# A change to a kernel

A Trainium2 kernel in raw Bass. Each change is traced through the code before it is run; then its result is given, and at the end why.

## The inputs

From the reference program:

~~~python
kernel_name = 'mk_xattn_ffn_d1_seqx_r2_62bb82'
~~~

The reference program's inputs, by name, type and shape:

~~~text
x: float32 [2, 2048, 512]
ctx_1024: float32 [2, 128, 512]
L0_xattn_Wq: float32 [512, 512]
L0_xattn_Wkv: float32 [512, 1024]
L0_ffn_w_gate: float32 [1536, 512]
L0_ffn_w_up: float32 [1536, 512]
L0_ffn_w_down: float32 [512, 1536]
~~~

## The kernel

This version passes the check below. Parts that the changes do not touch are left out, as marked.

~~~python
from contextlib import ExitStack
import concourse.bass as bass
from concourse import mybir
P = 128
B, S, D = 2, 2048, 512
KV = 128
I = 1536
T = B * S
EPS = 1e-5
QMAX = 32767.0
TINY = 1e-12
BLK = 32
NG = T // 512
TI = 4
KC = D // P
OC = I // P
UPG = OC // 2
NU = NG * UPG
GPB = NG // B
UW = 1024
NBLK = OC * D // BLK
SCALE = float(D) ** -0.5
ROUND = 12582912.0
PV_LAG = TI + 3
X2_LAG = PV_LAG + 1
# ... lines 26 to 33 stand in the diff
def low_count(c):
    return W_ORDER.index(c) + 1
WTOP = 2048.0
H_ODD = TI * (NG // 2)
H_EVEN = TI * (NG // 2 - 1)
KEPT = 23
SHELF = (8, 9, 10, 11, 12, 13, 14, 22, 23, 2, 3, 4, 5, 6, 7, 1, 15, 16, 17, 18, 19, 20, 21)
BENCH = (0, 1, 2, 3, 0, 1, 2, 3, 4, 5, 0, 1, 2, 3, 4, 5, 6, 7, 0, 1, 2, 3, 4, 5, 8)
PARKED = 16
BACK = (9, 6, 7, 0, 1, 2, 3, 4, 5, 8, 10, 11, 9, 6, 7, 0)
TURN = tuple(range(10)) + tuple(range(39, 48)) + tuple(range(10, 39))
A_UNITS = 32
B_UNIT = 33
STAY = 42
HOLD = (1, 2, 3, 4, 5, 8, 0, 6, 7, 9, 10, 11, 12, 13, 14, 15)
N_LD = 8
def tile_of(i):
    return STAY + i if i < 6 else i - 6
def half_of(q):
    return q if q < 2 else 2 * SHELF[(q - 2) // 2] + q % 2
HALF = {tile_of(TURN[q]): half_of(q) for q in range(NU)}
WHOLE = (3, 4, 5, 6)
SPLIT = (7, 0, 1, 2)
# ... lines 57 to 72 left out
    after, part_of, part_after, ring = {}, {t: 28 + t for t in range(4)}, {}, []
# ... lines 74 to 91 left out
AX = mybir.AxisListType
RMAX = bass.bass_isa.ReduceOp.max
def need(eng, sem, value):
    if isinstance(value, int) and value <= 0:
        return
    eng.wait_ge(sem, value)
def build(nc, x, ctx_in, wq_in, wkv_in, wg_in, wu_in, wd_in, out):
# ... lines 99 to 107 left out
    with ExitStack() as stack:
        def sem(name):
            return stack.enter_context(nc.semaphore(name))
        big = stack.enter_context(nc.sbuf_tensor("big", [P, 51200], F32))
        small = stack.enter_context(nc.sbuf_tensor("small", [P, 1840], F32))
        ps = stack.enter_context(nc.psum_tensor("ps", [P, 8, 512], F32))
        def part(start, words):
            return big[:, start:start + words]
        def cut(start, words):
            return small[:, start:start + words]
        X = part(0, 16384).rearrange("p (g i d) -> p g i d", g=NG, i=TI)
# ... lines 119 to 128 left out
        wd_prep = part(HT0 + 2048, 6144).bitcast(F16).rearrange("p (l c n) -> p l c n", l=2, c=OC)
# ... lines 130 to 135 left out
        WN = part(38912, 6144)
        U0 = 45056
        WU = part(U0, 6144).bitcast(F16).rearrange("p (l k o) -> p l k o", l=2, k=KC)
        WD = part(U0, 6144).bitcast(F16).rearrange("p (l c n) -> p l c n", l=2, c=OC)
# ... lines 140 to 155 left out
        s_int = cut(0, 1024).bitcast(U16).rearrange("p (s w) -> p s w", s=2)
# ... lines 157 to 174 left out
        def d1_stage(m):
            return x2_in[:, 0] if m >= 2 * (len(SPLIT) - 1) else cut(0, UW)
# ... lines 177 to 190 left out
        sign_in = cut(0, 1536).bitcast(I16).rearrange("p (s w) -> p s w", s=3)
        bn = cut(0, 192).rearrange("p (n s) -> p n s", n=32)
        ve = cut(256, 32)
        rs1 = cut(288, 32)
        nmax = cut(320, 32)
        rsum = cut(352, 32)
        rinv = cut(384, 32)
        negm = cut(416, 32)
        xsum = cut(192, 32)
        ssq = cut(224, 32)
        rs2 = cut(448, 32)
        ve1 = cut(1504, 32)
        smax = cut(480, 32)
        mv = cut(1800, 16).rearrange("p (n s) -> p n s", n=8)
        wmean = cut(1816, 4)
        half = cut(512, 32)
        bmax = cut(544, 192)
        binv = cut(736, 192)
        bscl = cut(928, 192)
        ident = cut(1120, 128)
        squares = cut(1248, 256).bitcast(mybir.dt.bfloat16)
        hcol = cut(1544, NG * TI // 2 + 2)
        gcol = cut(1544, 48)
        ucol = cut(1592, 48)
        scol = cut(1640, 2)
        ocol = cut(1688, 2 + NS)
        sc = cut(1736, 64)
        names = ("hmx hall gmx gall umx uall smx sall omx oall wmx0 wall0 wmx1 wall1 wmx2 wall2 "
# ... lines 219 to 224 stand in the diff
        wn_ld = {m: sem(f"wn_ld{m}") for m in (1, 2)}
        consts = sem("consts")
        pro_mm, pro_ev, pro_c = sem("pro_mm"), sem("pro_ev"), sem("pro_c")
        ve1_d, rs1_d = sem("ve1_d"), sem("rs1_d")
        xt_mm, xt_ev, sc_mm, nmax_d, exp_d = sem("xt_mm"), sem("xt_ev"), sem("sc_mm"), sem("nmax_d"), sem("exp_d")
        smax_d, rinv_d, late_d = sem("smax_d"), sem("rinv_d"), sem("late_d")
        pt_mm, pt_ev, av_mm, x2_d_s = sem("pt_mm"), sem("pt_ev"), sem("av_mm"), sem("x2_done")
        bn1_d, mv1_d, negm_d, ssq_d, ve2_d, rs2_d, h2_d = (sem(n) for n in
                                                           ("bn1_d", "mv1_d", "negm_d", "ssq_d", "ve2_d", "rs2_d", "h2_d"))
        ht_mm, ht_ev, hcol_d, x2_st = sem("ht_mm"), sem("ht_ev"), sem("hcol_d"), sem("x2_st")
        w_blk, w_inv, w_rnd, w_deq = sem("w_blk"), sem("w_inv"), sem("w_rnd"), sem("w_deq")
        wt_mm, wt_hi, wt_lo, wd_st = sem("wt_mm"), sem("wt_hi"), sem("wt_lo"), sem("wd_st")
        wu_turned, wd_turned = sem("wu_turned"), sem("wd_turned")
        wd_ld = [sem(f"wd_ld{r}") for r in range(UPG)]
        link = sem("link")
        col_max, col_all = sem("col_max"), sem("col_all")
        xinv_d, hq_d, hhi_d, hlo_d = sem("xinv_d"), sem("hq_d"), sem("hhi_d"), sem("hlo_d")
        g_mm, g_ev, g_mx = sem("g_mm"), sem("g_ev"), sem("g_mx")
        g_st = [sem("g_st0"), sem("g_st1")]
        u_mm, u_ev, u_mx = sem("u_mm"), sem("u_ev"), sem("u_mx")
        u_st = [sem("u_st0"), sem("u_st1")]
        sign_ev = sem("sign_ev")
# ... lines 247 to 279 left out
        def held_stored(eng, n):
            eng.wait_ge(held(n), 16 if n >= STAY + 4 else 16 * (PARKED // 4) + 16)
        def h_turned(eng, g):
            eng.wait_ge((wd_turned, wu_turned)[g % 2], 16 * TI * ((g + 1) // 2))
        def slot_free(eng, c):
            eng.wait_ge(o_mx, c + 1)
            if c % 2 == 0:
                eng.wait_ge(ph_d, c // 2 + 1)
        def d1_stored(eng, m):
            eng.wait_ge(d1_st, 16 * m + 16)
        @block.sync
        def _(sp):
            sp.dma_start(ctx_sb, ctx_in.rearrange("b s d -> s b d")).then_inc(ctx_ld, 16)
            sp.dma_start(wq, wq_in.rearrange("(k p) n -> p k n", p=P)).then_inc(wq_ld, 16)
            sp.dma_start(wkv[:, :, 0:D], wkv_in.rearrange("(k p) n -> p k n", p=P)[:, :, 0:D]).then_inc(wk_ld, 16)
            sp.dma_start(wkv[:, :, D:2 * D], wkv_in.rearrange("(k p) n -> p k n", p=P)[:, :, D:2 * D]).then_inc(wv_ld, 16)
            for g in range(NG):
                sp.dma_start(X[:, g].rearrange("p i d -> p (i d)"), x_v[g // GPB, g % GPB]).then_inc(x_ld[g], 16)
                if 1 <= g < 3:
                    g = g - 1
                    c = slice(g * OC // 2, (g + 1) * OC // 2)
                    sp.dma_start(WN.rearrange("p (c d) -> p c d", c=OC)[:, c],
                                 wg_in.rearrange("(c p) d -> p c d", p=P)[:, c]).then_inc(wg_ld[g], 16)
# ... lines 303 to 311 stand in the diff
            def turn_down_weights(l, h):
                sp.dma_start(wd_prep[:, l, :, h * P:(h + 1) * P], W_NAT[:, l, h * I:(h + 1) * I],
                             transpose=True).then_inc(wd_turned, 16)
            def turn_half(u):
                g = u // 2 + 1
                turned = hx[:, g % 2].rearrange("p (k i t) -> p k i t", k=KC, i=TI)
                if u % 2 == 0:
                    sp.wait_ge(hq_d, KC + g)
                    need(sp, hlo_d, KC + g - 2 if g > 2 else 0)
                for i in range(u % 2 * 2, u % 2 * 2 + 2):
                    sp.dma_start(turned[:, :, i], hq[:, g % 2, i * D:(i + 1) * D],
# ... lines 323 to 328 stand in the diff
                    if g == 6 and 2 <= n:
                        sp.wait_ge(wt_lo, 2 * OC + 3 * n - 3)
                        turn_down_weights(0, n - 2)
                        turn_down_weights(1, n - 2)
                    sp.wait_ge(g_ev, g * UPG + n + 1)
                    sp.dma_start(gate_d[g * UPG + n], gate_out[:, n % 2]).then_inc(g_st[n % 2], 16)
                    sp.wait_ge(sign_ev, g * UPG + n + 1)
                    sp.dma_start(sign_d[g * UPG + n], (sign_early if g < 3 else sign_late)[:, n % 2]).then_inc(sign_st[n % 2], 16)
                    if g * UPG + n < 2 * (NG - 1):
                        turn_half(g * UPG + n)
            for g in range(4):
                park_gate(g)
            sp.wait_ge(wt_lo, 2 * OC)
            sp.dma_start(WN.rearrange("p (h n) -> p h n", h=KC),
                         wd_in.rearrange("(h p) n -> p h n", p=P)).then_inc(wn_ld[2], 16)
            for g in range(4, NG - 1):
                park_gate(g)
            sp.wait_ge(wd_turned, 16 * (2 * KC + H_EVEN))
            sp.dma_start(wd_d, wd_prep.rearrange("p l c n -> p (l c n)")).then_inc(wd_st, 16)
            def fetch_gate(i):
                need(sp, g_ld[(i - 6) % N_LD], 16 * ((i - 6) // N_LD))
                sp.dma_start(place(i), gate_d[tile_of(i)]).then_inc(g_ld[(i - 6) % N_LD], 16)
            def park_sign(n):
# ... lines 352 to 450 left out
            wd_v = wd_d.rearrange("p (l c n) -> p l c n", l=2, c=OC)
# ... lines 452 to 541 left out
        def _(pool):
# ... lines 543 to 552 left out
            def all_max(k, src, dst):
                pool.wait_ge(col_max, k + 1)
                nc.gpsimd.partition_all_reduce(col[dst], col[src], P, RMAX).then_inc(col_all, 1)
            def quant_weights(at, blocks, base):
                w = WN[:, bass.ds(at * blocks * BLK, blocks * BLK)]
                wb = w.rearrange("p (n e) -> p n e", e=BLK)
                inv = binv[:, bass.ds(at * blocks, blocks)].unsqueeze(2).to_broadcast([P, blocks, BLK])
                scl = bscl[:, bass.ds(at * blocks, blocks)].unsqueeze(2).to_broadcast([P, blocks, BLK])
                nc.gpsimd.tensor_tensor(wb, wb, inv, ALU.mult).then_inc(w_inv, 1)
                pool.wait_ge(w_inv, base + at + 1)
                nc.gpsimd.tensor_scalar(w, w, ROUND, 1.0, ALU.add, ALU.mult).then_inc(w_rnd, 1)
                pool.wait_ge(w_rnd, 2 * base + 2 * at + 1)
                nc.gpsimd.tensor_scalar(w, w, -ROUND, 1.0, ALU.add, ALU.mult).then_inc(w_rnd, 1)
                pool.wait_ge(w_rnd, 2 * base + 2 * at + 2)
                nc.gpsimd.tensor_tensor(wb, wb, scl, ALU.mult).then_inc(w_deq, 1)
            def normalise(g):
                for r in (g, g + 1) if g + 2 == NG else (g,):
                    c = bass.ds(TI * r, TI)
                    pool.wait_ge(ve2_d, r + 1)
                    nc.gpsimd.tensor_tensor(rs2[:, c], ve[:, c], half[:, c], ALU.pow).then_inc(rs2_d, 1)
                pool.wait_ge(rs2_d, g + 1)
                for i in range(TI):
                    nc.gpsimd.tensor_scalar(H[:, g, i], X[:, g, i], negm[:, bass.ds(TI * g + i, 1)],
                                            rs2[:, bass.ds(TI * g + i, 1)], ALU.add, ALU.mult).then_inc(h2_d, 1)
            all_max(0, "wmx0", "wall0")
            pool.wait_ge(w_blk, 1)
            quant_weights(0, NBLK // 8, 0)
            rstd1(2)
            for at in (1, 2):
                quant_weights(at, NBLK // 8, 0)
            rstd1(3)
            for g in range(NG - 1):
# ... lines 585 to 593 stand in the diff
                quant_weights(at, NBLK // 8, 8)
            all_max(3, "wmx2", "wall2")
            pool.wait_ge(w_blk, 3)
            for at in range(8):
                quant_weights(at, NBLK // 8, 16)
            all_max(4, "gmx", "gall")
            all_max(5, "smx", "sall")
            all_max(6, "umx", "uall")
            all_max(7, "omx", "oall")
        @block.tensor
        def _(pe):
            def turn(dst, src):
                return nc.tensor.transpose(dst, src, ident)
            pe.wait_ge(consts, 5)
            pe.wait_ge(ctx_ld, 16)
            for b in range(B):
                for k in range(KC):
                    mm = turn(ps[:, b, k * P:(k + 1) * P], ctx_sb[:, b, k * P:(k + 1) * P])
                mm.then_inc(pro_mm, 1)
            pe.wait_ge(wq_ld, 16)
            for k in range(KC):
                for m in range(KC):
                    mm = turn(ps[:, 4 + k, m * P:(m + 1) * P], wq[:, k, m * P:(m + 1) * P])
# ... lines 617 to 619 left out
            for m in range(KC):
                for k in range(KC):
                    mm = nc.tensor.matmul(ps[:, 2 + m // 2, (m % 2) * 256:(m % 2) * 256 + 256],
# ... lines 623 to 626 left out
            def value(b):
                for k in range(KC):
                    mm = nc.tensor.matmul(ps[:, 4 + b], ctxT[:, k, b], wkv[:, k, D:2 * D],
# ... lines 630 to 636 left out
            for h in range(KC):
                for m in range(KC):
                    mm = nc.tensor.matmul(ps[:, 6 + h // 2, (h % 2) * 256:(h % 2) * 256 + 256],
# ... lines 640 to 645 left out
            def turn_x(n):
# ... lines 647 to 649 left out
                for k in range(KC):
                    mm = turn(ps[:, n % 2, k * P:(k + 1) * P], X[:, n // TI, n % TI, k * P:(k + 1) * P])
                mm.then_inc(xt_mm, 1)
            def scores(n):
# ... lines 654 to 657 left out
                for k in range(KC):
                    mm = nc.tensor.matmul(ps[:, 2 + g % 2, i * P:(i + 1) * P], xTs[:, n % 2, k], M[:, k, batch(g)],
                                          start=(k == 0), stop=(k == KC - 1))
                mm.then_inc(sc_mm, 1)
            def turn_p(g):
                need(pe, pt_ev, g)
                for i in range(TI):
                    pe.wait_ge(exp_d, TI * g + i + 1)
                    mm = turn(ps[:, 4, i * P:(i + 1) * P], Pe[:, i])
                mm.then_inc(pt_mm, 1)
            def attend(n):
                pe.wait_ge(pt_ev, n // TI + 1)
                need(pe, x2_d_s, n - 1)
                mm = nc.tensor.matmul(ps[:, 5 + n % 2], PTs[:, n // TI % 2, n % TI], V[:, batch(n // TI)],
                                      start=True, stop=True)
                mm.then_inc(av_mm, 1)
            def turn_h(n):
                need(pe, ht_ev, n)
                pe.wait_ge(h2_d, n + 1)
                for k in range(KC):
                    mm = turn(ps[:, 7, k * P:(k + 1) * P], H[:, 0, n, k * P:(k + 1) * P])
                mm.then_inc(ht_mm, 1)
            def turn_weights(c):
                bank = W_BANK[c]
                pe.wait_ge(w_deq, (2 * c + 4) // 3)
                if bank == 4 and c < 5:
                    pe.wait_ge(pt_ev, NG)
                if bank > 4 and c < 7:
                    pe.wait_ge(x2_d_s, NT + bank - 6)
                if bank in W_BANK[:c]:
                    pe.wait_ge(wt_lo, low_count(W_BANK.index(bank)))
                for k in range(KC):
                    mm = turn(ps[:, bank, k * P:(k + 1) * P], WN[:, c * D + k * P:c * D + (k + 1) * P])
# ... lines 691 to 697 stand in the diff
                    turn_p(n // TI - 1)
                if n < NT:
# ... lines 700 to 712 stand in the diff
                    for k in range(KC):
                        if done is g_mm and isinstance(g, int) and g + n + j == 0:
                            pe.wait_ge(hlo_d, k + 1)
                        for a, b in ((0, 0), (1, 0), (0, 1)):
                            mm = nc.tensor.matmul(ps[:, 2 * (n % 2) + j], w[:, a, k, o:o + P], XT[:, g, b, k],
                                                  start=(k == 0 and a + b == 0), stop=(k == KC - 1 and b == 1))
                mm.then_inc(done, 1)
            def product(w, g, mm_sem, ev_sem):
                for n in range(UPG):
                    need(pe, ev_sem, g * UPG + n - 1)
# ... lines 723 to 736 stand in the diff
            pe.wait_ge(wu_turned, 16 * (2 * KC + H_ODD))
            def raise_unit(g, n):
                b = 2 * ((n + 2) % 4)
                for j in range(2):
                    o = (2 * (n % UPG) + j) * P
                    for k in range(KC):
                        for a, c in ((0, 0), (1, 0), (0, 1)):
                            mm = nc.tensor.matmul(ps[:, b + j], WU[:, a, k, o:o + P], XT[:, g, c, k],
                                                  start=(k == 0 and a + c == 0), stop=(k == KC - 1 and c == 1))
                mm.then_inc(u_mm, 1)
            for n in range(2 * UPG):
                if 2 <= n < 4:
                    pe.wait_ge(g_ev, NU - 4 + n + 1)
                need(pe, u_ev, n - 3)
                raise_unit(n // UPG, n)
            with nc.tensor.Fori(1, NG // 2) as t:
                for n in range(2 * UPG):
                    pe.wait_ge(u_ev, 2 * UPG * t + n - 3)
                    raise_unit(2 * t + n // UPG, n)
            def first_pass(j):
                b0 = 4 * (j % 2)
                need(pe, d1_ev, 2 * j - 2)
                for n in range(UPG):
# ... lines 760 to 763 left out
                    for i in range(TI):
                        for c in range(2):
                            for b in range(2):
                                mm = nc.tensor.matmul(ps[:, b0 + i], halves[:, PART[t], c * 512 + i * P:c * 512 + i * P + P],
# ... lines 768 to 771 left out
            def down_whole(j):
# ... lines 773 to 775 left out
                for n in range(UPG):
# ... lines 777 to 779 left out
                    for i in range(TI):
                        for c in range(2):
                            at = slice(c * 512 + i * P, c * 512 + i * P + P)
                            for a, b in ((0, 0), (0, 1), (1, 0)):
                                o = Qf[:, HALF[whole(q)], at] if a else hi_place(q)[:, at]
                                mm = nc.tensor.matmul(ps[:, i], o, WD[:, b, 2 * n + c], start=(n == 0 and c + a + b == 0),
# ... lines 786 to 790 left out
            def down_split(j):
# ... lines 792 to 794 left out
                if j + 1 == len(SPLIT):
                    pe.wait_ge(rho_d, NS)
                    for i in range(TI):
                        for n in range(UPG):
                            for c in range(2):
                                at = slice(c * 512 + i * P, c * 512 + i * P + P)
                                mm = nc.tensor.matmul(ps[:, 4 + i], halves[:, PART[UPG * j + n], at], WD[:, 0, 2 * n + c],
# ... lines 802 to 804 left out
                for n in range(UPG):
                    t = UPG * j + n
                    pe.wait_ge(rho_d, t + 1)
                    for i in range(TI):
                        for c in range(2):
                            at = slice(c * 512 + i * P, c * 512 + i * P + P)
                            mm = nc.tensor.matmul(ps[:, 4 + i], halves[:, PART[t], at], WD[:, 0, 2 * n + c],
# ... lines 812 to 816 left out
            keep_warm(12, cut(1544, 96), 96, 4)
# ... lines 818 to 823 left out
        def _(act):
            def copy(dst, src):
                return nc.scalar.activation(dst, src, ACT.Copy)
            for b in range(B):
                act.wait_ge(pro_mm, b + 1)
                copy(ctxT[:, :, b], ps[:, b].rearrange("p (k s) -> p k s", k=KC)).then_inc(pro_ev, 1)
            for k in range(KC):
                act.wait_ge(pro_mm, k + 3)
                copy(wqT[:, :, k * P:(k + 1) * P], ps[:, 4 + k].rearrange("p (m s) -> p m s", m=KC)).then_inc(pro_ev, 1)
            for m in range(2):
                act.wait_ge(pro_mm, m + 7)
                copy(KT[:, 2 * m:2 * m + 2], ps[:, 2 + m].rearrange("p (k s) -> p k s", k=2)).then_inc(pro_ev, 1)
            act.wait_ge(pro_mm, 9)
            copy(V[:, 0], ps[:, 4]).then_inc(pro_ev, 1)
            for m in range(2):
                act.wait_ge(pro_mm, m + 10)
                copy(M[:, 2 * m:2 * m + 2].rearrange("p k b s -> p k (b s)"),
                     ps[:, 6 + m].rearrange("p (k s) -> p k s", k=2)).then_inc(pro_ev, 1)
            act.wait_ge(pro_mm, 12)
            copy(V[:, 1], ps[:, 5]).then_inc(pro_ev, 1)
            NT = NG * TI
            def take_xT(n):
                act.wait_ge(xt_mm, n + 1)
                need(act, sc_mm, n - 1)
                copy(xTs[:, n % 2], ps[:, n % 2].rearrange("p (k t) -> p k t", k=KC)).then_inc(xt_ev, 1)
            def exps(n):
# ... lines 850 to 852 left out
                nc.scalar.activation(Pe[:, i], ps[:, 2 + g % 2, i * P:(i + 1) * P], ACT.Exp, bias=nmax[:, n:n + 1],
                                     scale=rs1[:, n:n + 1], accum_out=rsum[:, n:n + 1]).then_inc(exp_d, 1)
            def take_pT(g):
                act.wait_ge(pt_mm, g + 1)
                need(act, av_mm, TI * (g - 1))
                copy(PTs[:, g % 2], ps[:, 4].rearrange("p (i t) -> p i t", i=TI)).then_inc(pt_ev, 1)
            def spread(n):
                act.wait_ge(negm_d, n + 1)
                need(act, ssq_d, n)
                nc.scalar.activation(squares, X[:, n // TI, n % TI], ACT.Square, bias=negm[:, n:n + 1],
                                     accum_out=ssq[:, n:n + 1]).then_inc(ssq_d, 1)
            def centre(n):
                act.wait_ge(negm_d, n + 1)
                act.wait_ge(av_mm, NT if n % TI == 1 else NT - TI)
                nc.scalar.activation(H[:, NG - 1, n % TI], X[:, NG - 1, n % TI], ACT.Identity,
                                     bias=negm[:, n:n + 1]).then_inc(late_d, 1)
            def scale_late(n):
                act.wait_ge(rs2_d, NG)
                act.wait_ge(late_d, TI)
                act.wait_ge(hcol_d, NT // 2 + 2)
                nc.scalar.activation(H[:, NG - 1, n % TI], H[:, NG - 1, n % TI], ACT.Copy,
                                     scale=rs2[:, n:n + 1]).then_inc(late_d, 1)
            def take_hT(n):
                act.wait_ge(ht_mm, n + 1)
                t = n * P
                copy(first_h[:, :, t:t + P], ps[:, 7].rearrange("p (k t) -> p k t", k=KC)).then_inc(ht_ev, 1)
            def weights_hi(c, bank):
                act.wait_ge(wt_mm, c + 1)
                copy(WG[:, 0, :, c * P:(c + 1) * P], ps[:, bank].rearrange("p (k o) -> p k o", k=KC)).then_inc(wt_hi, 1)
            def natural_hi(m, c):
                if c == 0:
                    act.wait_ge(w_deq, 8 + 8 * m)
                    if m == 2:
                        act.wait_ge(wu_turned, 16 * (2 * KC + H_ODD))
                    else:
# ... lines 888 to 894 stand in the diff
                    take_hT(n - H_LAG - 1)
                if n % TI == 1 and TI <= n < NT + TI:
                    for i in (2, 3):
                        exps(n - 1 - TI + i)
                if X2_LAG < n <= NT + X2_LAG:
# ... lines 900 to 906 stand in the diff
                        exps(n - TI + i)
                if n % TI == 2 and TI <= n < NT + TI:
                    take_pT(n // TI - 1)
            act.wait_ge(xinv_d, 1)
            for k in range(KC):
                nc.scalar.activation(hq[:, 0, k * 512:(k + 1) * 512], first_h[:, k], ACT.Copy,
                                     scale=col["xinv"]).then_inc(hq_d, 1)
            def h_int(g):
                if g == 2:
                    act.wait_ge(hlo_d, KC)
                if g > 2:
                    h_turned(act, g - 2)
                if g + 1 == NG:
                    act.wait_ge(late_d, 2 * TI)
                nc.scalar.activation(hq[:, g % 2], H[:, g].rearrange("p i d -> p (i d)"), ACT.Copy,
                                     scale=col["xinv"]).then_inc(hq_d, 1)
            h_int(1)
            for n in range(NT - TI, NT):
                scale_late(n)
            def take_gate(g, turned=None):
                for n in range(UPG):
                    kept = isinstance(g, int) and g * UPG + n >= STAY
                    dst = shelf[:, SHELF[n]] if kept else gate_out[:, n % 2]
                    act.wait_ge(g_mm, g * UPG + n + 1)
                    if not kept:
                        need(act, g_mx, g * UPG + n - 1)
                    elif n == 0:
                        act.wait_ge(wd_turned, 16 * (2 * KC + H_EVEN))
                    if not kept and not (isinstance(g, int) and g == 0 and n < 2):
                        act.wait_ge(g_st[n % 2], 16 * (g * (UPG // 2) + n // 2))
                    copy(dst, ps[:, 2 * (n % 2):2 * (n % 2) + 2].rearrange("p b w -> p (b w)")).then_inc(g_ev, 1)
                    u = g * UPG + n if isinstance(g, int) else NU
                    if u % 2 and u < 2 * NG - 3:
                        h_int((u + 3) // 2)
                    if turned is not None:
                        for c in (range(2 * n, 2 * n + 2) if turned == 1 else range(3 * n, min(3 * n + 3, OC))):
                            natural_hi(turned, c)
                    act.wait_ge(g_ev, g * UPG + n + 1)
                    if not (isinstance(g, int) and g == 0 and n < 2):
                        act.wait_ge(sign_st[n % 2], 16 * (g * (UPG // 2) + n // 2))
                    early = u < 3 * UPG
# ... lines 948 to 953 stand in the diff
            take_gate(3, 1)
            with nc.scalar.Fori(4, 6) as g:
                take_gate(g)
            take_gate(6, 2)
            take_gate(7)
            def take_up(n):
                b = 2 * ((n + 2) % 4)
                act.wait_ge(u_mm, n + 1)
                if n < STAY:
                    need(act, u_mx, n - 1)
                    need(act, u_st[n % 2], 8 * (n - n % 2))
                else:
                    q = TURN.index(KEPT + BACK.index(HOLD[n - STAY]))
                    act.wait_ge((bact_d, bdve_d)[q % 2], q // 2 + 1)
                copy(up_place(n), ps[:, b:b + 2].rearrange("p b w -> p (b w)")).then_inc(u_ev, 1)
            def gate_ready(i):
                if i >= 6:
                    act.wait_ge(g_ld[(i - 6) % N_LD], 16 * ((i - 6) // N_LD) + 16)
            def gate_int(i):
                gate_ready(i)
                need(act, sig_d, i - 1)
                nc.scalar.activation(g_int[:, i % 2], place(i), ACT.Copy, scale=col["ginv"]).then_inc(qact_d, 1)
            def gate_abs(i):
# ... lines 977 to 1023 left out
            def take_d1(m):
# ... lines 1025 to 1028 left out
                copy(d1_stage(m), ps[:, b:b + 2].rearrange("p b w -> p (b w)")).then_inc(d1_ev, 1)
# ... lines 1030 to 1066 left out
        def _(dve):
            count = [0]
            def linked(ins):
                count[0] += 1
                ins.then_inc(link, 1)
                dve.wait_ge(link, count[0])
            def scalar2(dst, src, s1, s2, op0=ALU.mult, op1=ALU.mult):
                linked(nc.vector.tensor_scalar(dst, src, s1, s2, op0, op1))
            step, lane, same = (bmax[:, 32 * k:32 * k + 32] for k in range(3))
            linked(nc.vector.memset(ident, 0.0))
            linked(nc.vector.memset(step[:, 0:1], 0.0))
            for w in (1, 2, 4, 8, 16):
                scalar2(step[:, w:2 * w], step[:, 0:w], float(w), 1.0, ALU.add, ALU.mult)
            linked(nc.vector.transpose(lane, step))
            linked(nc.vector.tensor_tensor(same, step, lane, ALU.is_equal))
            for q in range(4):
                r = slice(32 * q, 32 * q + 32)
                nc.vector.tensor_copy(ident[r, r], same[r]).then_inc(consts, 1)
            nc.vector.memset(half, -0.5).then_inc(consts, 1)
            linked(nc.vector.memset(scol, 0.0))
            linked(nc.vector.memset(ocol, 0.0))
            def block_max(at, parts, ready):
                n = NBLK // parts
                dve.wait_ge(ready, 16)
                return nc.vector.tensor_reduce(bmax[:, at * n:(at + 1) * n],
                                               WN[:, at * n * BLK:(at + 1) * n * BLK].rearrange("p (n e) -> p n e", e=BLK),
                                               AX.X, ALU.max, apply_absolute_value=True)
            def block_scales(m):
                scalar2(bscl, bmax, 1.0 / 7.0, TINY, ALU.mult, ALU.max)
                linked(nc.vector.reciprocal(binv, bscl))
                nc.vector.tensor_reduce(col[f"wmx{m}"], bscl, AX.X, ALU.max).then_inc(col_max, 1)
            def power_of_two(power, inv, whole):
                linked(nc.vector.tensor_scalar(col[inv].bitcast(I32), col[whole].bitcast(I32), 0x7F800000, None,
                                               ALU.bitwise_and))
                scalar2(col[power], col[inv], 1.0 / WTOP, 1.0)
                linked(nc.vector.reciprocal(col[inv], col[power]))
            def common_scale(m, k):
                dve.wait_ge(col_all, k + 1)
# ... lines 1105 to 1107 left out
            def stats1(n):
                if n % TI == 0:
                    dve.wait_ge(x_ld[n // TI], 16)
                nc.vector.bn_stats(bn[:, n], X[:, n // TI, n % TI]).then_inc(bn1_d, 1)
# ... lines 1112 to 1118 left out
            def score_max(g):
                c = slice(TI * g, TI * g + TI)
                dve.wait_ge(sc_mm, TI * g + TI)
                nc.vector.tensor_reduce(smax[:, c], ps[:, 2 + g % 2].rearrange("p (i s) -> p i s", i=TI), AX.X,
# ... lines 1123 to 1127 left out
            def residual(n):
# ... lines 1129 to 1135 left out
                nc.vector.scalar_tensor_tensor(X[:, g, i], ps[:, 5 + n % 2], rinv[:, n:n + 1], X[:, g, i],
# ... lines 1137 to 1144 left out
            def h_max(n):
# ... lines 1146 to 1153 left out
                nc.vector.tensor_reduce(hcol[:, j:j + 1], H[:, n // TI, i if lone else i - 1:i + 1], AX.XY, ALU.max,
                                        apply_absolute_value=True).then_inc(hcol_d, 1)
            def weights_lo(c):
                dve.wait_ge(wt_hi, c + 1)
                hi, lo = (WG[:, l, :, c * P:(c + 1) * P] for l in range(2))
                nc.vector.tensor_tensor(lo, ps[:, W_BANK[c]].rearrange("p (k o) -> p k o", k=KC), hi,
                                        ALU.subtract).then_inc(wt_lo, 1)
            def natural_lo(m, c):
                dve.wait_ge(wt_hi, m * OC + c + 1)
                if m == 2 and c == 0:
                    dve.wait_ge(wu_turned, 16 * (2 * KC + H_ODD))
                nc.vector.tensor_tensor(natural(1, m, c), WN[:, c * D:(c + 1) * D].rearrange("p (k o) -> p k o", k=KC),
                                        natural(0, m, c), ALU.subtract).then_inc(wt_lo, 1)
            dve.wait_ge(pro_ev, 6)
            linked(nc.vector.tensor_reduce(wmean, wqT, AX.X, ALU.add))
# ... lines 1169 to 1172 left out
            for g in range(2):
# ... lines 1174 to 1176 left out
                linked(block_max(g, 2, wg_ld[g]))
            for n in range(NT + H_LAG + 2):
# ... lines 1179 to 1185 left out
                        var1(n // TI + 2)
                if X2_LAG <= n < NT + X2_LAG:
                    mean2(n - X2_LAG)
                if n % TI == 1 and X2_LAG + TI < n <= NT + X2_LAG + 1:
                    var2((n - 1 - X2_LAG) // TI - 1)
                if n == 0:
                    block_scales(0)
                if n == 1:
                    common_scale(0, 0)
                if W_SLOT + 4 <= n < W_SLOT + 4 + W_EARLY:
                    weights_lo(W_ORDER[n - W_SLOT - 4])
                for i in LATE_AT.get(n - 1, ()):
                    h_max(NT - TI + i)
                if H_LAG + 1 < n <= NT - 3 * TI + H_LAG + 1:
                    h_max(n - H_LAG - 2)
                if n in PAIR_AT:
                    h_max(PAIR_AT[n])
            def quant_scale(scale, inv, tmp, rec, whole, factor):
                scalar2(col[tmp], col[whole], factor, 1.0 / QMAX)
                scalar2(col[scale], col[tmp], TINY, None, ALU.max, ALU.bypass)
                linked(nc.vector.reciprocal(col[rec], col[scale]))
                return nc.vector.tensor_scalar(col[inv], col[rec], factor, None, ALU.mult)
            dve.wait_ge(hcol_d, NT // 2 + 2)
# ... lines 1209 to 1214 stand in the diff
            quant_scale("xs", "xinv", "gt", "grc", "hall", 1.0).then_inc(xinv_d, 1)
            dve.wait_ge(x2_st, 16 * NG)
            for k in range(KC):
                src, hi, lo = hq[:, 0, k * 512:(k + 1) * 512], XT[:, 0, 0, k], XT[:, 0, 1, k]
                dve.wait_ge(hq_d, k + 1)
# ... lines 1220 to 1226 stand in the diff
                h_turned(dve, g)
                nc.vector.tensor_copy(hi, hx[:, g % 2]).then_inc(hhi_d, 1)
                dve.wait_ge(hhi_d, g + KC)
                nc.vector.tensor_tensor(lo, hx[:, g % 2], hi, ALU.subtract).then_inc(hlo_d, 1)
            scalar2(col["fg"], col["xs"], col["pw0"], 1.0)
            def gate_max(g, turned=None, units=range(UPG)):
                for n in units:
                    dve.wait_ge(g_ev, g * UPG + n + 1)
                    kept = isinstance(g, int) and g * UPG + n >= STAY
# ... lines 1236 to 1252 stand in the diff
            block_scales(2)
            common_scale(2, 3)
            gate_max(4, units=range(2, UPG))
            gate_max(5)
            gate_max(6, 2)
            gate_max(7)
            dve.wait_ge(g_mx, NU)
            nc.vector.tensor_reduce(col["gmx"], gcol, AX.X, ALU.max).then_inc(col_max, 1)
            dve.wait_ge(col_all, 5)
            quant_scale("gsc", "ginv", "gt", "grc", "gall", col["fg"]).then_inc(ginv_d, 1)
            scalar2(col["fu"], col["xs"], col["pw1"], 1.0)
            def up_max(n):
                dve.wait_ge(u_ev, n + 1)
                nc.vector.tensor_reduce(ucol[:, n:n + 1], up_place(n), AX.X, ALU.max,
                                        apply_absolute_value=True).then_inc(u_mx, 1)
            def gate_int(i):
                if i >= 6:
                    dve.wait_ge(g_ld[(i - 6) % N_LD], 16 * ((i - 6) // N_LD) + 16)
                need(dve, sig_d, i - 1)
                nc.vector.tensor_scalar(g_int[:, i % 2], place(i), col["ginv"], None, ALU.mult).then_inc(qdve_d, 1)
            def sig_int(i):
                dve.wait_ge(sig_d, i + 1)
# ... lines 1275 to 1297 left out
            for n in range(NU):
# ... lines 1299 to 1304 left out
                if n == B_UNIT:
                    dve.wait_ge(a_mx, NU)
                    nc.vector.tensor_reduce(col["smx"], scol, AX.X, ALU.max).then_inc(col_max, 1)
                    scalar2(col["su"], col["gsc"], 1.0 / 65536.0, 1.0)
                    dve.wait_ge(col_all, 6)
# ... lines 1310 to 1322 left out
            nc.vector.tensor_reduce(col["umx"], ucol, AX.X, ALU.max).then_inc(col_max, 1)
            dve.wait_ge(col_all, 7)
# ... lines 1325 to 1328 left out
            for t in range(NS):
# ... lines 1330 to 1337 left out
                nc.vector.tensor_reduce(ocol[:, 2 + t:3 + t], at, AX.X, ALU.max, apply_absolute_value=True).then_inc(o_mx, 1)
# ... lines 1339 to 1345 left out
            nc.vector.tensor_reduce(col["omx"], ocol, AX.X, ALU.max).then_inc(col_max, 1)
# ... lines 1347 to 1370 left out
            def finish(f, r):
# ... lines 1372 to 1378 left out
                nc.vector.scalar_tensor_tensor(at, ps[:, b + 2 * r:b + 2 * r + 2].rearrange("p b w -> p (b w)"),
                                               col["fin"], at, ALU.mult, ALU.add).then_inc(fin_d, 1)
# ... lines 1381 to 1390 left out
            dve.wait_ge(col_all, 8)
            linked(quant_scale("osc", "oinv", "ot", "orc", "oall", col["oo"]))
            for q in range(NS):
# ... lines 1394 to 1402 left out
                if q == 0:
                    scalar2(col["fin"], col["osc"], col["pw2"], 1.0)
                    scalar2(col["fin1"], col["fin"], col["oinv"], 1.0 / D1_SCALE)
# ... lines 1406 to 1418 left out
            for i in range(TI):
                at = x2_home(NG - 1, i // 2)[:, i % 2 * 512:i % 2 * 512 + 512]
                dve.wait_ge(sn_mm, 2 * (len(SPLIT) - 1) + i + 1)
                nc.vector.scalar_tensor_tensor(at, ps[:, 4 + i], col["fin"], at, ALU.mult, ALU.add).then_inc(fin_d, 1)
# ... lines 1423 to 1442 left out
~~~

## The check

Each version is built for the chip and then run in the instruction-level simulator with its race detector on. The run must end, and the outputs must be finite and agree with the reference within bounds. A version can fail by a data race, a semaphore race, a deadlock, NaN or inf, wrong values, a read of memory that it has not written, or a refusal by the build. The simulator fills memory that was never written with NaN and refuses most reads of bytes that still belong to an earlier tile. The race detector takes semaphore waits and drains, with what follows from them, as order. Queue order serves between TensorE's matmuls and transposes, except in the row-tile case below; on another engine it does not order a compute instruction's write after an earlier compute instruction's read, whatever the distance. It also counts as data races, when nothing orders them, two engines on one PSUM bank and 32-partition quadrant, reads included; two matmuls from different row tiles of one tiling mode into one bank and quadrant; and two Pool instructions in which different Q7 cores both read or both write the same 16 partitions, the cores being counted from each operand's start partition. A wait on an engine's compute instruction covers its earlier compute instructions. Most reads of SBUF or PSUM bytes last written under another tensor's name are refused, padding included.

## Change 1, to the kernel above

~~~diff
--- before.py
+++ after.py
@@ -26,8 +26,9 @@
 H_LAG = X2_LAG + TI + 3
 W_SLOT = NG * TI + PV_LAG
 W_BANK = (0, 1, 2, 3, 4, 5, 6, 2, 3, 4, 5, 6)
-W_ORDER = (2, 3, 4, 5, 6, 0, 1, 7, 8, 9, 10, 11)
-W_EARLY = 5
+W_ORDER = (2, 3, 0, 1, 7, 8, 4, 5, 6, 9, 10, 11)
+W_EARLY = 2
+W_LAST = 9
 LATE = (0, 2, 3, 1)
 LATE_AT = {NG * TI + X2_LAG - 3: LATE[:1], NG * TI + X2_LAG - 1: LATE[1:2], NG * TI + X2_LAG: LATE[2:]}
 PAIR_AT = {NG * TI + X2_LAG + 1: 21, NG * TI + X2_LAG + 2: 23, NG * TI + X2_LAG + 5: 25, NG * TI + X2_LAG + 6: 27}
@@ -219,6 +220,8 @@
                  "pw0 pw1 pw2 rpw xs xinv fg gt gsc grc ginv fu usc uinv ut urc st ssc sinv src su ot osc "
                  "oinv orc oo fin okn fin1").split()
         col = {n: sc[:, k:k + 1] for k, n in enumerate(names)}
+        col["hall"] = ps[:, 7, P:P + 1]
+        h_row = cut(1248, P)[0:1]
         x_ld = [sem(f"x_ld{g}") for g in range(NG)]
         ctx_ld, wq_ld, wk_ld, wv_ld = sem("ctx_ld"), sem("wq_ld"), sem("wk_ld"), sem("wv_ld")
         wg_ld = [sem("wg_ld0"), sem("wg_ld1")]
@@ -303,9 +306,6 @@
             with nc.sync.Fori(0, NG) as g:
                 sp.wait_ge(x2_d_s, TI * g + TI)
                 sp.dma_start(x2_d[g], X[:, g].rearrange("p i d -> p (i d)")).then_inc(x2_st, 16)
-            sp.wait_ge(wt_lo, OC)
-            sp.dma_start(WN.rearrange("p (c d) -> p c d", c=OC),
-                         wu_in.rearrange("(c p) d -> p c d", p=P)).then_inc(wn_ld[1], 16)
             def turn_up_weights(l, k):
                 sp.dma_start(WU[:, l, k].rearrange("p (c o) -> p c o", c=OC), W_NAT[:, l, k * I:(k + 1) * I],
                              transpose=True).then_inc(wu_turned, 16)
@@ -323,6 +323,10 @@
                                  transpose=True).then_inc((wd_turned, wu_turned)[g % 2], 16)
             def park_gate(g):
                 for n in range(UPG):
+                    if g == 0 and n == 3:
+                        sp.wait_ge(wt_lo, OC)
+                        sp.dma_start(WN.rearrange("p (c d) -> p c d", c=OC),
+                                     wu_in.rearrange("(c p) d -> p c d", p=P)).then_inc(wn_ld[1], 16)
                     if g == 4 and n >= 2:
                         turn_up_weights(0, n - 2)
                         turn_up_weights(1, n - 2)
@@ -585,9 +589,9 @@
                 normalise(g)
                 if g < 4:
                     rstd1(g + 4)
-                if g < 5:
+                if g < 4:
                     quant_weights(g + 3, NBLK // 8, 0)
-            all_max(1, "hmx", "hall")
+            quant_weights(7, NBLK // 8, 0)
             all_max(2, "wmx1", "wall1")
             pool.wait_ge(w_blk, 2)
             for at in range(8):
@@ -691,7 +695,7 @@
                 mm.then_inc(wt_mm, 1)
             turn_x(0)
             pe.wait_ge(pro_ev, 12)
-            for n in range(W_SLOT + OC):
+            for n in range(W_SLOT + W_LAST):
                 if n + 1 < NT:
                     turn_x(n + 1)
                 if n % TI == 2 and TI <= n < NT + TI:
@@ -700,13 +704,21 @@
                     scores(n)
                 if PV_LAG <= n < NT + PV_LAG:
                     attend(n - PV_LAG)
-                if W_SLOT <= n < W_SLOT + OC:
+                if W_SLOT <= n < W_SLOT + W_LAST:
                     if n == W_SLOT:
                         pe.wait_ge(xt_ev, NT)
                         pe.wait_ge(exp_d, NT)
                     turn_weights(n - W_SLOT)
                 if H_LAG <= n < TI + H_LAG:
                     turn_h(n - H_LAG)
+            def keep_warm(count, square, width, bank):
+                for _ in range(count):
+                    nc.tensor.matmul(ps[0:width, bank, 0:width], square, square, start=True, stop=True)
+            keep_warm(4, ident, P, 7)
+            pe.wait_ge(col_max, 2)
+            nc.tensor.transpose(ps[0:1, 7, 0:P], col["hmx"], ident).then_inc(ht_mm, 1)
+            pe.wait_ge(ht_ev, TI + 1)
+            nc.tensor.transpose(col["hall"], h_row, ident[0:1, 0:1]).then_inc(col_all, 1)
             def unit(w, g, n, done):
                 for j in range(2):
                     o = (2 * n + j) * P
@@ -723,14 +735,12 @@
                     if isinstance(g, int) and g == 0 and ev_sem is g_ev:
                         pe.wait_ge(wt_lo, (low_count(1), low_count(8), low_count(8), low_count(8), low_count(9), OC)[n])
                     unit(w, g, n, mm_sem)
+                    if isinstance(g, int) and g == 0 and ev_sem is g_ev and n < OC - W_LAST:
+                        turn_weights(W_LAST + n)
             def gate(g):
                 if not (isinstance(g, int) and g == 0):
                     pe.wait_ge(hlo_d, g + KC)
                 product(WG, g, g_mm, g_ev)
-            def keep_warm(count, square, width, bank):
-                for _ in range(count):
-                    nc.tensor.matmul(ps[0:width, bank, 0:width], square, square, start=True, stop=True)
-            keep_warm(8, ident, P, 7)
             gate(0)
             with nc.tensor.Fori(1, NG) as g:
                 gate(g)
@@ -888,7 +898,7 @@
                         act.wait_ge(hq_d, KC + NG - 1)
                 copy(natural(0, m, c), WN[:, c * D:(c + 1) * D].rearrange("p (k o) -> p k o", k=KC)).then_inc(wt_hi, 1)
             take_xT(0)
-            for n in range(W_SLOT + OC + 1):
+            for n in range(W_SLOT + W_LAST + 1):
                 if n + 1 < NT:
                     take_xT(n + 1)
                 if H_LAG < n <= TI + H_LAG:
@@ -900,7 +910,7 @@
                     spread(n - X2_LAG - 1)
                     for i in LATE_AT.get(n, ()):
                         centre(NT - TI + i)
-                if W_SLOT < n <= W_SLOT + OC:
+                if W_SLOT < n <= W_SLOT + W_LAST:
                     weights_hi(n - W_SLOT - 1, W_BANK[n - W_SLOT - 1])
                 if n % TI == 0 and TI <= n < NT + TI:
                     for i in (0, 1):
@@ -948,6 +958,8 @@
                     if u < 2 or u == 3 * UPG:
                         act.wait_ge(hq_d, KC + 1 if early else KC + NG - 1)
                     nc.scalar.activation((sign_early if early else sign_late)[:, n % 2], dst, ACT.Sign).then_inc(sign_ev, 1)
+                    if u < OC - W_LAST:
+                        weights_hi(W_LAST + u, W_BANK[W_LAST + u])
             take_gate(0)
             for g in range(1, 3):
                 take_gate(g)
@@ -1209,6 +1221,9 @@
             dve.wait_ge(rs2_d, NG)
             linked(nc.vector.tensor_tensor(hcol[:, NT // 2 - 2:], hcol[:, NT // 2 - 2:], rs2[:, NT - TI:], ALU.mult))
             nc.vector.tensor_reduce(col["hmx"], hcol, AX.X, ALU.max).then_inc(col_max, 1)
+            dve.wait_ge(ht_mm, TI + 1)
+            linked(nc.vector.tensor_reduce(col["fin"][0:1], ps[0:1, 7, 0:P], AX.X, ALU.max))
+            nc.vector.tensor_copy(h_row, col["fin"][0:1].to_broadcast([1, P])).then_inc(ht_ev, 1)
             for c in W_ORDER[W_EARLY:W_EARLY + 2]:
                 weights_lo(c)
             dve.wait_ge(col_all, 2)
@@ -1220,7 +1235,7 @@
                 nc.vector.tensor_copy(hi, src).then_inc(hhi_d, 1)
                 dve.wait_ge(hhi_d, k + 1)
                 nc.vector.tensor_tensor(lo, src, hi, ALU.subtract).then_inc(hlo_d, 1)
-            for c in W_ORDER[W_EARLY + 2:]:
+            for c in W_ORDER[W_EARLY + 2:W_LAST]:
                 weights_lo(c)
             def split_h(g):
                 hi, lo = (XT[:, g, l].rearrange("p k t -> p (k t)") for l in range(2))
@@ -1236,17 +1251,20 @@
                     nc.vector.tensor_reduce(gcol[:, bass.ds(g * UPG + n, 1)], shelf[:, SHELF[n]] if kept else gate_out[:, n % 2],
                                             AX.X, ALU.max, apply_absolute_value=True).then_inc(g_mx, 1)
                     u = g * UPG + n if isinstance(g, int) else NU
+                    if u < OC - W_LAST:
+                        weights_lo(W_LAST + u)
                     if u % 2 and 3 <= u < 2 * NG:
                         split_h(u // 2)
                     if turned is not None:
                         for c in (range(2 * n, 2 * n + 2) if turned == 1 else range(3 * n, min(3 * n + 3, OC))):
                             natural_lo(turned, c)
             gate_max(0)
+            gate_max(1, units=range(2))
             linked(block_max(0, 1, wn_ld[1]))
             block_scales(1)
             common_scale(1, 2)
-            for g in range(1, 3):
-                gate_max(g)
+            gate_max(1, units=range(2, UPG))
+            gate_max(2)
             gate_max(3, 1)
             gate_max(4, units=range(2))
             linked(block_max(0, 1, wn_ld[2]))
~~~

### Trace

1. Hunks in order.
- Constants: `W_ORDER` is reordered, `W_EARLY` goes 5→2, and `W_LAST = 9` is new.
- `col["hall"]` moves to PSUM bank 7, column 128. `h_row` is small words 1248..1375 of partition 0.
- SP: the `wt_lo >= OC` wait and the `wu_in` load move to `park_gate(0)`, n == 3.
- Pool: the `quant_weights` calls shift so that part 7 follows the loop, and `all_max(1)` goes.
- PE: the loop stops after turn 8. `keep_warm` goes 8→4, two transposes are added (`ht_mm`, `col_all`), and turns 9..11 sit behind gate units 0..2.
- ACT: the hi copies 9..11 move into `take_gate`.
- DVE: a row max and broadcast (`ht_ev`) are added, the lo order is new, lo 9..11 move into `gate_max`, and `block_max` for wn_ld[1] moves behind units 6 and 7.

2. Does the DVE order match `W_ORDER`? The early loop does 2, 3. After hmx come indices 2..3, which are 0, 1. Before the gates come indices 4..8, which are 7, 8, 4, 5, 6. `weights_lo(W_LAST + u)` for u = 0, 1, 2 gives 9, 10, 11. The counts are 2→1, 3→2, 0→3, 1→4, 7→5, 8→6, 4→7, 5→8, 6→9, 9→10, 10→11, 11→12. They agree with `low_count`.

3. Do the gate units wait for their weights? The waits are `(low_count(1), low_count(8), low_count(8), low_count(8), low_count(9), OC)` = 4, 6, 6, 6, 10, 12.
- Unit 0 reads columns 0, 1 (count 4).
- Unit 1 reads 2, 3 and overwrites banks 2, 3 of turns 7, 8 (count 6).
- Unit 2 reads 4, 5 and needs 8, yet its own wait is 6. The turns in between add waits: `turn_weights(9)` (bank 4) waits for low_count(4) = 7, and `turn_weights(10)` (bank 5) for low_count(5) = 8. Both stand before unit 2 on PE, so 8 is reached.
- Unit 3 reads 6, 7 and needs 9. `turn_weights(11)` (bank 6) waits for low_count(6) = 9 just before it.
- Unit 4 needs 10 and unit 5 needs 12, both stated.
The suspicion about unit 2 ends on `need`-free but real waits in `turn_weights`.

4. PSUM reuse. Turn 7 in bank 2 waits for wt_lo 1 and turn 8 in bank 3 for 2. The early DVE slots n = 43, 44 supply those, after wt_hi 3 and 4. Unit 0 writes banks 0, 1 after lo 0, 1. Turns 9..11 in banks 4..6 wait for lo 4..6. Each lo follows its hi by `dve.wait_ge(wt_hi, c + 1)`, so ACT's reads are covered too.

5. Pool. `w_deq` is required at (2c+4)//3: 6 for c = 8, 7 for c = 9, 8 for c = 10 and 11. Parts 0, 1, 2 precede the loop, g = 0..3 does 3..6, and part 7 follows it, giving 8. `w_inv, base + at + 1` = 8 fits. No pool step there waits for PE's gate.

6. Bank 7 chain. `keep_warm(4, ident, P, 7)` overwrites what ACT's `take_hT(3)` read. Turn 8 waited for wt_lo 2, thus wt_hi 4, and ACT issued those copies after take_hT(3), so the read is covered. `pe.wait_ge(col_max, 2)` is met by block_scales(0) plus hmx. The first transpose has K = 128, M = 1, N = 128 and an output [1,128]. It makes ht_mm 5. DVE waits for 5, reduces, links, and writes `h_row`, making ht_ev 5. PE waits for 5. The second transpose has K = 1, M = 128, N = 1 against `ident[0:1, 0:1]`, with output [128,1]. It starts at partition 0 and writes fp32 to PSUM, which is legal. Its first_mm flag clears bits, not data, as the Trainium skill's PSUM page states.

7. Does `col["hall"]` live long enough? DVE reads it after `dve.wait_ge(col_all, 2)` as one PSUM input with immediate factors. Units use banks 0..3 and turns use 4..6. The next bank 7 writer is `raise_unit` at n = 1, long after xinv. No engine touches bank 7 during the read.

8. Does `h_row` alias `squares`? ACT's last spread is at n = 40. DVE passes `rs2_d, NG` and wt_hi waits behind it, so the write is ordered. Both are views of `small`, and the [1,128] row is fully written before PE reads it. `col["fin"]` is scratch, written again before its real use.

9. Semaphores with two incrementing engines. For col_all, Pool gives 1, and DVE waited for it in common_scale(0, 0) before hmx, so PE's increment follows. Pool's `all_max(2)` needs col_max 3, which DVE gives after its col_all 2 wait. common_scale(1, 2) waits for 3, which matches. For ht_ev, ACT's four precede DVE's through the wt_hi chain, and PE waits for 5.

10. Deadlock by hand. Before the gates DVE needs only hi 0..8, col_all and hq_d. ACT supplies those before take_gate. Unit 0 needs 4, and turn 9 needs 7. ACT u = 0 copies, signs, then waits for wt_mm 10, which PE gives after unit 0. DVE u = 0 waits for wt_hi 10. At u = 1, h_int(2) wants hlo_d 4, already reached, and turn 10 has its 8. At u = 2 ACT needs g_st[0] 16, which SP gives at n = 0, and hi 11 waits for turn 11, whose 9 is present. SP at n = 3 waits for wt_lo 12, reached at DVE u = 2. At u = 3 h_int(3) wants turned halves 0, 1, issued at SP n = 0, 1. Nothing is circular.

11. The moved load of WN follows wt_lo 12, so all turns and dequantisations are finished. DVE's block_max waits for wn_ld[1] after unit 7, and SP has issued it by then. split_h(3) at u = 7 needs halves 4, 5, which SP issues at n = 4, 5. bmax and binv are rewritten only after that load, hence after Pool's part 7.

12. Which orders went with the old early SP wait? The stores and `turn_half` now follow only g_ev and hq_d. g_ev 1 already implies xinv and all h maxima; what it lacks is lo 7, 8, 4, 5, 6, the turns, hi copies and lo of 9..11 and Pool's part 7, which touch WN, WG, binv and bscl. The placement of hx and sign_early is in lines left out, but both stay in use beside live WG and the scales in later gates.

13. Weighing: no fault was found. The riskiest access is unit 2's read of weight columns 4, 5 under its stale wait of 6; `pe.wait_ge(wt_lo, low_count(W_BANK.index(bank)))` in turn 10 closes it. The single-column transpose is the next risk, and looks legal. The version is expected to pass.

Verdict before the run: it passes the check (chance of passing: 86 in 100).

### Result

The version passed the check.

## Why change 1 passed

A near version deadlocked:

~~~text
DeadlockException: Deadlock detected!
simulate(): machine quiescent with 30 timeline(s) still parked — deadlock:
  core 0 I-1208: parked on SemWait { wait: SyncWait { sync_type: semaphore, id: 162, ant_name: Some("col_max"), wait_mode: sem_ge_imm, wait_value: Some(3), wait_reg: None }, receive_overhead_ns: 35 }
  core 0 I-2114: parked on SemWait { wait: SyncWait { sync_type: semaphore, id: 169, ant_name: Some("g_ev"), wait_mode: sem_ge_imm, wait_value: Some(3), wait_reg: None }, receive_overhead_ns: 12 }
[cut]
~~~

From that version to this one:

~~~diff
--- before.py
+++ after.py
@@ -307,7 +307,4 @@
                 sp.wait_ge(x2_d_s, TI * g + TI)
                 sp.dma_start(x2_d[g], X[:, g].rearrange("p i d -> p (i d)")).then_inc(x2_st, 16)
-            sp.wait_ge(wt_lo, OC)
-            sp.dma_start(WN.rearrange("p (c d) -> p c d", c=OC),
-                         wu_in.rearrange("(c p) d -> p c d", p=P)).then_inc(wn_ld[1], 16)
             def turn_up_weights(l, k):
                 sp.dma_start(WU[:, l, k].rearrange("p (c o) -> p c o", c=OC), W_NAT[:, l, k * I:(k + 1) * I],
@@ -327,4 +324,8 @@
             def park_gate(g):
                 for n in range(UPG):
+                    if g == 0 and n == 3:
+                        sp.wait_ge(wt_lo, OC)
+                        sp.dma_start(WN.rearrange("p (c d) -> p c d", c=OC),
+                                     wu_in.rearrange("(c p) d -> p c d", p=P)).then_inc(wn_ld[1], 16)
                     if g == 4 and n >= 2:
                         turn_up_weights(0, n - 2)
@@ -1259,9 +1260,10 @@
                             natural_lo(turned, c)
             gate_max(0)
+            gate_max(1, units=range(2))
             linked(block_max(0, 1, wn_ld[1]))
             block_scales(1)
             common_scale(1, 2)
-            for g in range(1, 3):
-                gate_max(g)
+            gate_max(1, units=range(2, UPG))
+            gate_max(2)
             gate_max(3, 1)
             gate_max(4, units=range(2))
~~~

The easiest place to break is the SP queue. Turns 9..11 now follow gate units 0..2, and DVE runs `weights_lo(11)` only at u = 2, after `dve.wait_ge(g_ev, g * UPG + n + 1)`, that is g_ev 3. ACT makes that increment only after `act.wait_ge(g_st[n % 2], 16 * (g * (UPG // 2) + n // 2))`, g_st[0] at 16, which SP's store of unit 0 gives.

The near version kept `sp.wait_ge(wt_lo, OC)` in front of all gate and sign stores. There `wt_lo` stops at 11 of 12: SP waits for DVE, DVE for ACT's third copy, ACT for SP's first store. The message shows a wait on `g_ev` for 3, likely DVE's at u = 2 or PE's before unit 4, and one on `col_max` for 3, likely Pool's `all_max(2)`, which needs `block_scales(1)` behind `gate_max(0)`. The SP and ACT waits are not in the printed part.

Here `if g == 0 and n == 3` puts the wait behind the stores of units 0..2, so the cycle is open. The moved `block_max` is not part of the cure by the code: once SP issues the load, nothing in it depends on DVE; that split was not run. The rule, from the code: a wait in a queue must not precede the store its own increment depends on.

On a chip. No chip run of this version is shown, and a pass in the simulator leaves that open.

The trace in hindsight. The forecast was right. Step 10 decided it: "At u = 2 ACT needs g_st[0] 16, which SP gives at n = 0", followed by SP's wait for 12 at n = 3, reached at DVE u = 2. That is exactly the cycle the near version closed. Two sentences of step 10 are wrong by the code, without effect on the verdict: ACT does not supply `col_all`, whose first increment is Pool's and second PE's, and before the gates DVE also waits for `ht_mm` and `x2_st`. Step 12 says that the stores and `turn_half` follow only g_ev and hq_d; they also wait for `sign_ev` and `hlo_d`. The closing step ranked unit 2's weight read as the riskiest access; its waits of 7 and 8 in turns 9 and 10 hold, but the slot of SP's wait was the narrower point. Step 12 left the placement of hx and sign_early to left-out lines; the pass shows no race there in the simulator.

To carry over. When weight work is moved in between units of a later loop, recheck every queue that waits for its final count: with two output slots, that wait must stand behind the stores that free the slots needed by the last moved piece.
